# A change to a kernel

A Trainium2 kernel in Tile. Each change is traced through the code before it is run; then its result is given, and at the end why.

## The kernel

This version passes the check below. Lines that stand in the diff are not repeated here, as marked.

~~~python
from contextlib import ExitStack
import concourse.bass as bass
import concourse.tile as tile
from concourse import mybir
# ... lines 5 to 10 stand in the diff
AX = mybir.AxisListType
P = 128
C = 64
D = 512
DH = 1024
# ... lines 16 to 22 stand in the diff
@with_exitstack
def kernel_body(
# ... lines 25 to 30 stand in the diff
    mask_col: bass.AP,
    mask_node: bass.AP,
    W1T: bass.AP,
    b1: bass.AP,
    gamma: bass.AP,
    beta: bass.AP,
    W2T: bass.AP,
    b2: bass.AP,
    w: bass.AP,
    a: bass.AP,
    gW1: bass.AP,
    gb1: bass.AP,
    gW2: bass.AP,
    gb2: bass.AP,
    gW3: bass.AP,
    gb3: bass.AP,
    Wqkv: bass.AP,
    Wout: bass.AP,
    bout: bass.AP,
    out: bass.AP,
):
    nc = tc.nc
    NT = x.shape[0]
    NPAIR = NT // P
# ... lines 55 to 67 stand in the diff
    nc.vector.tensor_add(identc, ident[:, 0:C], ident[:, C:P])
    bones = const.tile([P, 2, C], FP, name="bones")
# ... lines 70 to 191 stand in the diff
            0.0,
# ... lines 193 to 396 stand in the diff
        mx = small.tile([P, 8], FP, name=f"mx_{q}_{p}", tag="mx")
        nc.vector.reduce_max(mx, d, axis=AX.X)
        nc.vector.tensor_sub(d, d, bcast(mx, 8))
        nc.scalar.activation(d, d, AF.Exp)
        sm = small.tile([P, 8], FP, name=f"sum_{q}_{p}", tag="sum")
        nc.vector.reduce_sum(sm, d, axis=AX.X)
        nc.vector.reciprocal(sm, sm)
# ... lines 404 to 508 stand in the diff
    L3_gnn_W_qkv, L3_gnn_W_out, L3_gnn_b_out,
):
    import numpy as np
    import concourse.bacc as bacc
    from concourse.bass_utils import run_bass_kernel_spmd
    N, C_, D_ = np.shape(x)
    n_pair = N // 2
    mask = np.ascontiguousarray(nodemask).view(np.uint8)
# ... lines 517 to 522 stand in the diff
        mask_col=mask.reshape(n_pair, P).T,
        mask_node=mask.T,
        W1T=np.asarray(L0_gnn_W1).T,
        b1=L0_gnn_b1,
        gamma=L0_gnn_gamma,
        beta=L0_gnn_beta,
        W2T=np.asarray(L0_gnn_W2).T,
        b2=L0_gnn_b2,
        w=L1_gnn_w,
        a=L1_gnn_a,
        gW1=L2_gnn_W1,
        gb1=L2_gnn_b1,
        gW2=L2_gnn_W2,
        gb2=L2_gnn_b2,
        gW3=L2_gnn_W3,
        gb3=L2_gnn_b3,
        Wqkv=wqkv.reshape(D, 3 * D),
        Wout=L3_gnn_W_out,
        bout=L3_gnn_b_out,
    )
    nc = bacc.Bacc("TRN2", target_bir_lowering=False, num_devices=1)
    arrays, args = {}, {}
    for name, v in ins.items():
        v = np.ascontiguousarray(v)
        arrays[f"in_{name}_dram"] = v
        args[name] = nc.dram_tensor(
            f"in_{name}_dram", v.shape, mybir.dt.from_np(v.dtype), kind="ExternalInput"
        ).ap()
    args["out"] = nc.dram_tensor("out_0_dram", (N * C, D), FP, kind="ExternalOutput").ap()
    with tile.TileContext(nc) as tc:
        kernel_body(tc, **args)
    r = run_bass_kernel_spmd(nc, [arrays], core_ids=[0])
    return r.results[0]["out_0_dram"].reshape(N, C, D)
~~~

## The check

Each version is built for the chip and then run in the instruction-level simulator with its race detector on. The run must end, and the outputs must be finite and agree with the reference within bounds. A version can fail by a data race, a semaphore race, a deadlock, NaN or inf, wrong values, a read of memory that it has not written, or a refusal by the build. The simulator fills memory that was never written with NaN and refuses most reads of bytes that still belong to an earlier tile. Tile gives a tile its slot at its first write; tiles of one tag take their slots in the order in which the code first writes them, while other ready work may be reordered; a deadlock over slots is found when the kernel is built. The race detector takes semaphore waits and drains, with what follows from them, as order. Queue order serves between TensorE's matmuls and transposes, except in the row-tile case below; on another engine it does not order a compute instruction's write after an earlier compute instruction's read, whatever the distance. It also counts as data races, when nothing orders them, two engines on one PSUM bank and 32-partition quadrant, reads included; two matmuls from different row tiles of one tiling mode into one bank and quadrant; and two Pool instructions in which different Q7 cores both read or both write the same 16 partitions, the cores being counted from each operand's start partition. A wait on an engine's compute instruction covers its earlier compute instructions. Most reads of SBUF or PSUM bytes last written under another tensor's name are refused, padding included.

## Change 1, to the kernel above

~~~diff
--- before.py
+++ after.py
@@ -5,6 +5,7 @@
 from concourse.masks import make_identity
 from concourse._compat import with_exitstack
 FP = mybir.dt.float32
+FR = mybir.dt.float32r
 U8 = mybir.dt.uint8
 AF = mybir.ActivationFunctionType
 ALU = mybir.AluOpType
@@ -16,7 +17,6 @@
 HEADS = 8
 G = 4
 KD = D // P
-KH = DH // P
 EPS = 1e-5
 BIG = 3.4028234663852886e38
 LA = LD = LG = 0.33
@@ -25,6 +25,7 @@
     ctx: ExitStack,
     tc: tile.TileContext,
     x: bass.AP,
+    adj: bass.AP,
     adjT: bass.AP,
     mask_nat: bass.AP,
     mask_grp: bass.AP,
@@ -55,13 +56,24 @@
     NGRP = NPAIR // G
     SCALE = 64 ** -0.5
     const = ctx.enter_context(tc.tile_pool(name="const", bufs=1))
+    bias = ctx.enter_context(tc.tile_pool(name="bias", bufs=1))
+    wts = ctx.enter_context(tc.tile_pool(name="wts", bufs=12))
+    xp = ctx.enter_context(tc.tile_pool(name="xp", bufs=11))
+    k4 = ctx.enter_context(tc.tile_pool(name="k4", bufs=6))
+    k2 = ctx.enter_context(tc.tile_pool(name="k2", bufs=12))
     grp = ctx.enter_context(tc.tile_pool(name="grp", bufs=2))
-    xp = ctx.enter_context(tc.tile_pool(name="xp", bufs=8))
-    work = ctx.enter_context(tc.tile_pool(name="work", bufs=2))
-    small = ctx.enter_context(tc.tile_pool(name="small", bufs=4))
-    ps_mm = ctx.enter_context(tc.tile_pool(name="ps_mm", bufs=2, space=bass.MemoryType.PSUM))
-    ps_gt = ctx.enter_context(tc.tile_pool(name="ps_gt", bufs=2, space=bass.MemoryType.PSUM))
-    ps_pv = ctx.enter_context(tc.tile_pool(name="ps_pv", bufs=2, space=bass.MemoryType.PSUM))
+    small = ctx.enter_context(tc.tile_pool(name="small", bufs=5))
+    dram = ctx.enter_context(tc.tile_pool(name="dram", bufs=1, space=bass.MemoryType.DRAM))
+    psum = ctx.enter_context(tc.tile_pool(name="psum", bufs=8, space=bass.MemoryType.PSUM))
+    def sb2(shape, dt, name):
+        return k2.tile(shape, dt, name=name, tag="k2")
+    def sb4(shape, dt, name):
+        return k4.tile(shape, dt, name=name, tag="k4")
+    def bank(shape, name):
+        return psum.tile(shape, FP, name=name, tag="ps")
+    xd = [
+        [dram.tile([G * P, D], FP, name=f"xd{n}_{q}") for q in range(NGRP)] for n in range(2)
+    ]
     ident = const.tile([P, P], FP, name="ident")
     make_identity(nc, ident)
     identc = const.tile([P, C], FP, name="identc")
@@ -70,122 +82,109 @@
     nc.vector.memset(bones, 0.0)
     nc.vector.memset(bones[0:C, 0, :], 1.0)
     nc.vector.memset(bones[C:P, 1, :], 1.0)
-    ones = const.tile([P, P], FP, name="ones")
-    nc.vector.memset(ones, 1.0)
-    eps_t = const.tile([P, 1], FP, name="eps_t")
-    nc.vector.memset(eps_t, EPS)
-    def load_row(src, n, name, eng):
-        t = const.tile([P, n], FP, name=name)
-        eng.dma_start(out=t, in_=src.partition_broadcast(P))
+    mhalf = const.tile([P, 1], FP, name="mhalf")
+    nc.gpsimd.memset(mhalf, -0.5)
+    def block_diagonal(name):
+        t = const.tile([P, G, 2, C], FP, name=name)
+        nc.gpsimd.memset(t, 0.0)
         return t
-    def load_weight(src, kc, n, name, eng):
-        t = const.tile([P, kc, n], FP, name=name)
-        eng.dma_start(out=t, in_=src.rearrange("(c p) f -> p c f", p=P))
+    abds = [block_diagonal(f"abd{n}") for n in range(3)]
+    ebds = [block_diagonal(f"ebd{n}") for n in range(2)]
+    def load_abd(n, q):
+        t = abds[n % len(abds)]
+        src = adjT[q * 2 * G : (q + 1) * 2 * G].rearrange("(p g) e i -> g e p i", g=2)
+        for g in range(2):
+            nc.sync.dma_start(out=t[g * C : (g + 1) * C, :, g, :], in_=src[g])
         return t
-    def load_group(q):
-        atc = grp.tile([P, G, C], FP, name=f"atc_{q}", tag="atc")
+    def load_compact(src, q, name):
+        t = grp.tile([P, G, C], FP, name=f"{name}_{q}", tag=name)
         nc.sync.dma_start(
-            out=atc,
-            in_=adjT[q * 2 * G : (q + 1) * 2 * G].rearrange("(p g) e i -> (g e) p i", g=2),
+            out=t,
+            in_=src[q * 2 * G : (q + 1) * 2 * G].rearrange("(p g) e i -> (g e) p i", g=2),
         )
+        return t
+    def load_x(src, phase, q):
         xs = []
         for p in range(G):
-            xt = xp.tile([P, D], FP, name=f"x_{q}_{p}", tag="x")
-            t0 = (q * G + p) * P
-            nc.sync.dma_start(out=xt, in_=x[t0 : t0 + P, :])
+            xt = xp.tile([P, D], FP, name=f"x{phase}_{q}_{p}", tag="x")
+            nc.sync.dma_start(out=xt, in_=src[p * P : (p + 1) * P, :])
             xs.append(xt)
-        mj = grp.tile([P, 2 * G, C], U8, name=f"mj_{q}", tag="mj")
-        nc.sync.dma_start(
-            out=mj.rearrange("p g j -> p (g j)"),
-            in_=mask_nat[q].partition_broadcast(P),
-        )
-        mr = grp.tile([P, G, C], U8, name=f"mr_{q}", tag="mr")
-        for g in range(2):
-            nc.sync.dma_start(
-                out=mr[g * C : (g + 1) * C].rearrange("p a i -> p (a i)"),
-                in_=mask_grp[g, q * G * C : (q + 1) * G * C].partition_broadcast(C),
-            )
-        return atc, xs, mj, mr
-    loaded = {0: load_group(0)}
-    w1 = load_weight(W1T, KD, DH, "w1", nc.scalar)
-    b1_bc = load_row(b1, DH, "b1_bc", nc.gpsimd)
-    ga_bc = load_row(gamma, DH, "ga_bc", nc.gpsimd)
-    be_bc = load_row(beta, DH, "be_bc", nc.gpsimd)
-    b2_bc = load_row(b2, D, "b2_bc", nc.gpsimd)
-    w2 = load_weight(W2T, KH, D, "w2", nc.scalar)
-    ww = load_weight(w, KD, D, "ww", nc.gpsimd)
-    gw = [load_weight(t, KD, D, f"gw{n}", nc.scalar) for n, t in enumerate((gW1, gW2, gW3))]
-    gb = [load_row(t, D, f"gb{n}", nc.gpsimd) for n, t in enumerate((gb1, gb2, gb3))]
-    wqkv = load_weight(Wqkv, KD, 3 * D, "wqkv", nc.scalar)
-    wo = load_weight(Wout, KD, D, "wo", nc.gpsimd)
-    bo_bc = load_row(bout, D, "bo_bc", nc.gpsimd)
-    mcol8 = const.tile([P, NPAIR], U8, name="mcol8")
-    nc.gpsimd.dma_start(out=mcol8, in_=mask_col)
-    mcol = const.tile([P, NPAIR], FP, name="mcol")
-    nc.vector.tensor_copy(mcol, mcol8)
-    mi8 = const.tile([P, 2 * NPAIR], U8, name="mi8")
-    for h2 in range(2):
-        nc.gpsimd.dma_start(out=mi8[h2 * C : (h2 + 1) * C], in_=mask_node)
-    mi = const.tile([P, 2 * NPAIR], FP, name="mi")
-    nc.vector.tensor_copy(mi, mi8)
-    wa_bc = const.tile([P, D], FP, name="wa_bc")
-    def make_wa():
-        a_bc = work.tile([P, D], FP, name="a_bc", tag="sm")
-        nc.gpsimd.dma_start(out=a_bc, in_=a.partition_broadcast(P))
-        wa_col = small.tile([P, KD], FP, name="wa_col", tag="wa_col", bufs=1)
-        for c in range(KD):
-            prod = work.tile([P, D], FP, name=f"waprod_{c}", tag="g", bufs=4)
-            nc.vector.tensor_mul(prod, ww[:, c, :], a_bc)
-            nc.vector.reduce_sum(wa_col[:, c : c + 1], prod, axis=AX.X)
-        dg = work.tile([P, KD, P], FP, name="wa_diag", tag="g", bufs=4)
-        for c in range(KD):
-            nc.vector.tensor_scalar_mul(dg[:, c, :], ident, wa_col[:, c : c + 1])
-        wa_ps = ps_gt.tile([P, D], FP, name="wa_ps", tag="gt")
-        nc.tensor.matmul(wa_ps, ones, dg.rearrange("p c d -> p (c d)"), start=True, stop=True)
-        nc.scalar.copy(wa_bc, wa_ps)
-    def layer_norm(t, n, key):
-        k = n // 512
-        st = small.tile([P, k, 6], FP, name=f"st_{key}", tag=f"st{k}")
-        for c in range(k):
-            nc.vector.bn_stats(st[:, c, :], t[:, c * 512 : (c + 1) * 512])
+        return xs
+    def x_rows(q):
+        return x[q * G * P : (q + 1) * G * P, :]
+    def load_row(src, dst):
+        nc.gpsimd.dma_start(out=dst, in_=src.partition_broadcast(P))
+    def prep_weight(src, c0, name, store):
+        hi = wts.tile([P, KD, 512], FR, name=f"{name}_hi", tag="w")
+        lo = wts.tile([P, KD, 512], FR, name=f"{name}_lo", tag="w")
+        store[name] = (hi, lo)
+        sr = src.rearrange("(c p) f -> p c f", p=P)
+        raws = []
+        for h in range(2):
+            raw = sb4([P, 2, 512], FP, f"{name}_raw{h}")
+            nc.scalar.dma_start(out=raw, in_=sr[:, 2 * h : 2 * h + 2, c0 : c0 + 512])
+            raws.append(raw)
+        yield
+        for h in range(2):
+            cs = slice(2 * h, 2 * h + 2)
+            nc.scalar.copy(hi[:, cs, :], raws[h])
+            nc.vector.tensor_sub(lo[:, cs, :], raws[h], hi[:, cs, :].bitcast(FP))
+            yield
+    W = {}
+    def split(ps, shape, key):
+        hi = sb2(shape, FR, f"{key}_hi")
+        lo = sb2(shape, FR, f"{key}_lo")
+        nc.scalar.copy(hi, ps)
+        nc.vector.tensor_sub(lo, ps, hi.bitcast(FP))
+        return hi, lo
+    def rstd(mv, key):
+        rs = small.tile([P, 1], FP, name=f"rs_{key}", tag="rs")
+        nc.gpsimd.tensor_scalar(rs, mv[:, 1:2], EPS, None, ALU.add)
+        nc.gpsimd.tensor_tensor(rs, rs, mhalf, ALU.pow)
+        return rs
+    def layer_norm(t, key):
+        st = small.tile([P, 6], FP, name=f"st_{key}", tag="st")
+        nc.vector.bn_stats(st, t)
         mv = small.tile([P, 2], FP, name=f"mv_{key}", tag="mv")
-        nc.vector.bn_aggr(mv, st.rearrange("p c s -> p (c s)"))
-        rs = small.tile([P, 1], FP, name=f"rs_{key}", tag="rs")
-        nc.scalar.activation(rs, mv[:, 1:2], AF.Sqrt, bias=eps_t)
-        nc.vector.reciprocal(rs, rs)
+        nc.vector.bn_aggr(mv, st)
+        rs = rstd(mv, key)
         nc.vector.tensor_scalar(t, t, mv[:, 0:1], rs, ALU.subtract, ALU.mult)
     def graph_T(src, c0, mat, key):
-        ps = ps_gt.tile([P, 4, P], FP, name=f"gt_{key}", tag="gt")
+        ps = bank([P, 4, P], f"gt_{key}")
         for c in range(4):
             nc.tensor.matmul(
                 ps[:, c, :], src[:, (c0 + c) * P : (c0 + c + 1) * P], mat, start=True, stop=True
             )
-        t = work.tile([P, 4, P], FP, name=f"aT_{key}", tag="aT", bufs=5)
-        nc.scalar.copy(t, ps)
-        return t
-    def project(parts, wt, cols, key):
-        ps = ps_mm.tile([P, 512], FP, name=f"mm_{key}", tag="mm")
-        n = len(parts)
-        for c in range(n):
-            nc.tensor.matmul(ps, parts[c], wt[:, c, cols], start=(c == 0), stop=(c == n - 1))
-        return ps
-    def chunks(t):
-        return [t[:, c, :] for c in range(4)]
+        return split(ps, [P, 4, P], key)
+    def project(ps, parts, wname, first=True, last=True):
+        hi, lo = parts
+        whi, wlo = W[wname]
+        for c in range(4):
+            nc.tensor.matmul(ps, hi[:, c, :], whi[:, c, :], start=first and c == 0, stop=False)
+            nc.tensor.matmul(ps, hi[:, c, :], wlo[:, c, :], start=False, stop=False)
+        for c in range(4):
+            nc.tensor.matmul(ps, lo[:, c, :], whi[:, c, :], start=False, stop=last and c == 3)
     def bcast(t, n):
         return t.unsqueeze(2).to_broadcast([P, n, C])
-    def block_diag(dst, src, n):
-        for p in range(n):
-            nc.vector.tensor_mul(
-                dst[:, p],
-                src[:, p].unsqueeze(1).to_broadcast([P, 2, C]),
-                bones,
-            )
-    def prepare(q):
-        atc, xs, mj, mr = loaded[q]
-        abd = grp.tile([P, G, 2, C], FP, name=f"abd_{q}", tag="abd")
-        block_diag(abd, atc, G)
-        abd_p = [abd[:, p].rearrange("p g i -> p (g i)") for p in range(G)]
-        ht = work.tile([P, G, P], FP, name=f"ht_{q}", tag="ht", bufs=1)
+    def flat(t):
+        return t.rearrange("p g i -> p (g i)")
+    groups = {}
+    ngroup = [0]
+    def prologue0(q):
+        g = groups[0, q] = {}
+        n = ngroup[0]
+        ngroup[0] += 1
+        g["xs"] = load_x(x_rows(q), 0, q)
+        abd = load_abd(n, q)
+        nat = load_compact(adj, q, "nat")
+        wbc = grp.tile([P, G, C], FP, name=f"wbc_{q}", tag="e", bufs=1)
+        for gg in range(2):
+            first = adj[q * 2 * G : (q + 1) * 2 * G, 0, :].rearrange("(p g) e -> g p e", g=2)
+            nc.sync.dma_start(
+                out=wbc[gg * C : (gg + 1) * C], in_=first[gg].partition_broadcast(C)
+            )
+        yield
+        ht = sb2([P, G, P], FP, f"ht_{q}")
         nc.vector.tensor_scalar(
             ht.rearrange("p a t -> p (a t)"),
             abd.rearrange("p a g i -> p (a g i)"),
@@ -193,204 +192,186 @@
             None,
             ALU.not_equal,
         )
-        def guarded_inverse(dst, src, key):
-            gt0 = small.tile([P, G], FP, name=f"gt0_{key}", tag="gt0")
-            nc.vector.tensor_scalar(gt0, src, 0.0, None, ALU.is_gt)
-            safe = small.tile([P, G], FP, name=f"safe_{key}", tag="safe")
-            nc.vector.tensor_mul(safe, src, gt0)
-            nc.vector.tensor_sub(safe, safe, gt0)
-            nc.vector.tensor_scalar_add(safe, safe, 1.0)
-            nc.vector.reciprocal(safe, safe)
-            nc.vector.tensor_mul(dst, safe, gt0)
-        be = small.tile([P, G], FP, name=f"be_{q}", tag="be")
-        nc.vector.reduce_sum(be, ht, axis=AX.X)
-        beinv = small.tile([P, G], FP, name=f"beinv_{q}", tag="beinv")
-        guarded_inverse(beinv, be, f"be_{q}")
-        hb = work.tile([P, G, P], FP, name=f"hb_{q}", tag="pt")
+        sums = small.tile([P, 2, G], FP, name=f"sums_{q}", tag="sums")
+        nc.vector.reduce_sum(sums[:, 0, :], ht, axis=AX.X)
+        nc.vector.scalar_tensor_tensor(nat, nat, 0.0, wbc, ALU.not_equal, ALU.mult)
+        nc.vector.reduce_sum(sums[:, 1, :], nat, axis=AX.X)
+        gt0 = small.tile([P, 2, G], FP, name=f"gt0_{q}", tag="gt0")
+        nc.vector.tensor_scalar(gt0, sums, 0.0, None, ALU.is_gt)
+        inv = small.tile([P, 2, G], FP, name=f"inv_{q}", tag="inv")
+        nc.vector.tensor_mul(inv, sums, gt0)
+        nc.vector.tensor_sub(inv, inv, gt0)
+        nc.vector.tensor_scalar_add(inv, inv, 1.0)
+        nc.vector.reciprocal(inv, inv)
+        nc.vector.tensor_mul(inv, inv, gt0)
+        g["dinv"] = inv[:, 1, :]
+        yield
+        hb = sb2([P, G, P], FP, f"hb_{q}")
+        nc.vector.tensor_mul(hb, ht, inv[:, 0, :].unsqueeze(2).to_broadcast([P, G, P]))
+        ps = bank([P, G, P], f"sps_{q}")
         for p in range(G):
-            nc.vector.tensor_scalar_mul(hb[:, p, :], ht[:, p, :], beinv[:, p : p + 1])
-        s_ps = ps_gt.tile([P, G, P], FP, name=f"sps_{q}", tag="gt")
-        for p in range(G):
-            nc.tensor.matmul(s_ps[:, p, :], ht[:, p, :], hb[:, p, :], start=True, stop=True)
-        sm = grp.tile([P, G, P], FP, name=f"smat_{q}", tag="smat", bufs=1)
-        nc.scalar.copy(sm, s_ps)
-        wcol = small.tile([P, G], FP, name=f"wcol_{q}", tag="wcol")
-        nc.vector.tensor_add(wcol, abd[:, :, 0, 0], abd[:, :, 1, 0])
-        d_ps = ps_gt.tile([P, 2 * G], FP, name=f"dps_{q}", tag="gt")
-        for p in range(G):
-            nc.tensor.matmul(d_ps[:, p : p + 1], ht[:, p, :], wcol[:, p : p + 1], start=True, stop=True)
-            nc.tensor.matmul(d_ps[:, G + p : G + p + 1], abd_p[p], ones[:, 0:1], start=True, stop=True)
-        drow = grp.tile([P, 2 * G], FP, name=f"drow_{q}", tag="drow")
-        nc.vector.tensor_copy(drow, d_ps)
-        dinv = grp.tile([P, G], FP, name=f"dinv_{q}", tag="dinv")
-        guarded_inverse(dinv, drow[:, 0:G], f"d_{q}")
-        return dict(
-            xs=xs, atc=atc, abd=abd_p, sm=sm, dinv=dinv, rowsum=drow[:, G:],
-            mj=mj, mr=mr, ebd={}, r={}, hs={},
-        )
-    def prepare_masks(g, q):
-        neg = grp.tile([P, 2 * G, C], FP, name=f"neg_{q}", tag="neg", bufs=1)
-        nc.vector.tensor_mul(neg, g["mj"], bcast(mi[:, q * 2 * G : (q + 1) * 2 * G], 2 * G))
-        nc.vector.tensor_scalar(neg, neg, BIG, BIG, ALU.mult, ALU.subtract)
-        m2 = work.tile([P, G, C], FP, name=f"m2_{q}", tag="m2", bufs=1)
-        nc.vector.tensor_mul(m2, g["mr"], bcast(mcol[:, q * G : (q + 1) * G], G))
-        adt = grp.tile([P, G, C], FP, name=f"adt_{q}", tag="adt", bufs=1)
-        nc.scalar.activation(adt, g["atc"], AF.Exp, scale=-1.0)
-        nc.vector.tensor_scalar_mul(adt, adt, LD)
-        nc.vector.scalar_tensor_tensor(adt, g["atc"], LG, adt, ALU.mult, ALU.add)
-        nc.vector.tensor_mul(adt, adt, m2)
-        g["neg"], g["adt"] = neg, adt
-    def l0_a(g, q, p):
-        return graph_T(g["xs"][p], 0, g["sm"][:, p, :], f"l0_{q}_{p}")
-    def l0_b(g, q, p, aT):
-        xt, dinv = g["xs"][p], g["dinv"][:, p : p + 1]
-        h = work.tile([P, DH], FP, name=f"h_{q}_{p}", tag="h")
+            nc.tensor.matmul(ps[:, p, :], ht[:, p, :], hb[:, p, :], start=True, stop=True)
+        g["sm"] = grp.tile([P, G, P], FP, name=f"smat_{q}", tag="g2k")
+        nc.scalar.copy(g["sm"], ps)
+    def pair0(q, p):
+        g, key = groups[0, q], f"0_{q}_{p}"
+        xt, s, dinv = g["xs"][p], g["sm"][:, p, :], g["dinv"][:, p : p + 1]
+        aT = graph_T(xt, 0, s, f"a{key}")
+        nc.vector.scalar_tensor_tensor(xt, xt, 2.0, b2_bc, ALU.mult, ALU.add)
+        yield
+        h = sb4([P, DH], FP, f"h{key}")
+        st = small.tile([P, 2, 6], FP, name=f"sth_{key}", tag="sth")
         for n in range(2):
             cols = slice(n * 512, (n + 1) * 512)
-            ps = project(chunks(aT), w1, cols, f"l0w1_{q}_{p}_{n}")
+            ps = bank([P, 512], f"h{key}_{n}")
+            project(ps, aT, f"w1_{n}")
             nc.vector.scalar_tensor_tensor(h[:, cols], ps, dinv, b1_bc[:, cols], ALU.mult, ALU.add)
-        nc.scalar.activation(h, h, AF.Relu)
-        layer_norm(h, DH, f"h_{q}_{p}")
-        nc.vector.tensor_mul(h, h, ga_bc)
-        nc.vector.tensor_add(h, h, be_bc)
-        nc.vector.scalar_tensor_tensor(xt, xt, 2.0, b2_bc, ALU.mult, ALU.add)
-        return h
-    def l0_c(g, q, p, h):
-        s = g["sm"][:, p, :]
-        return chunks(graph_T(h, 0, s, f"l0h0_{q}_{p}")) + chunks(graph_T(h, 4, s, f"l0h1_{q}_{p}"))
-    def l0_d(g, q, p, hT):
-        xt, dinv = g["xs"][p], g["dinv"][:, p : p + 1]
-        ps = project(hT, w2, slice(0, D), f"l0w2_{q}_{p}")
+            nc.scalar.activation(h[:, cols], h[:, cols], AF.Relu)
+            nc.vector.bn_stats(st[:, n, :], h[:, cols])
+            if n == 0:
+                yield
+        mv = small.tile([P, 2], FP, name=f"mvh_{key}", tag="mv")
+        nc.vector.bn_aggr(mv, st.rearrange("p c s -> p (c s)"))
+        rs = rstd(mv, f"h{key}")
+        for n in range(2):
+            cols = slice(n * 512, (n + 1) * 512)
+            nc.vector.scalar_tensor_tensor(
+                h[:, cols], h[:, cols], mv[:, 0:1], ga_bc[:, cols], ALU.subtract, ALU.mult
+            )
+            nc.vector.scalar_tensor_tensor(
+                h[:, cols], h[:, cols], rs, be_bc[:, cols], ALU.mult, ALU.add
+            )
+        yield
+        hTs = [graph_T(h, 0, s, f"h0{key}")]
+        yield
+        hTs.append(graph_T(h, 4, s, f"h1{key}"))
+        yield
+        ps = bank([P, 512], f"y{key}")
+        project(ps, hTs[0], "w2_0", last=False)
+        yield
+        project(ps, hTs[1], "w2_1", first=False)
         nc.vector.scalar_tensor_tensor(xt, ps, dinv, xt, ALU.mult, ALU.add)
-        layer_norm(xt, D, f"l0_{q}_{p}")
-    def l1_sums(g, q, half):
-        key = f"{q}_{half}"
-        s2 = small.tile([P, 2], FP, name=f"s2_{key}", tag="s2")
-        for k in range(2):
-            prod = work.tile([P, D], FP, name=f"xwa_{key}_{k}", tag="g", bufs=4)
-            nc.vector.tensor_mul(prod, g["xs"][2 * half + k], wa_bc)
-            nc.vector.reduce_sum(s2[:, k : k + 1], prod, axis=AX.X)
-        e = work.tile([P, 2, C], FP, name=f"e_{key}", tag="m2", bufs=1)
-        nc.vector.tensor_mul(e, identc.unsqueeze(1).to_broadcast([P, 2, C]), bcast(s2, 2))
-        g["sums"] = s2, e
-    def l1_scores(g, q, half):
-        key = f"{q}_{half}"
-        s2, e = g.pop("sums")
-        ss = ps_gt.tile([P, 2, C], FP, name=f"ss_{key}", tag="gt")
+        layer_norm(xt, key)
+        nc.sync.dma_start(out=xd[0][q][p * P : (p + 1) * P, :], in_=xt)
+    def prologue1(q):
+        g = groups[1, q] = {}
+        n = ngroup[0]
+        ngroup[0] += 1
+        g["xs"] = load_x(xd[0][q], 1, q)
+        abd = load_abd(n, q)
+        ebd = ebds[n % len(ebds)]
+        nat = load_compact(adj, q, "nat")
+        yield
+        s = small.tile([P, G], FP, name=f"s_{q}", tag="s")
+        for p in range(G):
+            junk = sb2([P, D], FP, f"xwa_{q}_{p}")
+            nc.vector.scalar_tensor_tensor(
+                junk, g["xs"][p], 1.0, wa_bc, ALU.mult, ALU.mult, accum_out=s[:, p : p + 1]
+            )
+            if p % 2:
+                yield
+        e = grp.tile([P, G, C], FP, name=f"e_{q}", tag="e", bufs=1)
+        nc.vector.tensor_mul(e, identc.unsqueeze(1).to_broadcast([P, G, C]), bcast(s, G))
+        ss = bank([P, G, C], f"ss_{q}")
         nc.tensor.matmul(
-            ss.rearrange("p a i -> p (a i)"),
-            bones.rearrange("p g j -> p (g j)"),
-            e.rearrange("p a i -> p (a i)"),
-            start=True,
-            stop=True,
+            flat(ss), flat(bones), flat(e), start=True, stop=True
         )
-        t = work.tile([P, 2, C], FP, name=f"t_{key}", tag="t", bufs=1)
-        nc.vector.tensor_add(t, ss, bcast(s2, 2))
+        yield
+        t = grp.tile([P, G, C], FP, name=f"t_{q}", tag="t", bufs=1)
+        nc.vector.tensor_add(t, ss, bcast(s, G))
         nc.scalar.activation(t, t, AF.Tanh, scale=0.125)
+        yield
         nc.vector.scalar_tensor_tensor(t, t, 0.1, t, ALU.mult, ALU.max)
         nc.scalar.activation(t, t, AF.Exp, scale=8.0)
-        nc.vector.tensor_mul(t, t, g["atc"][:, 2 * half : 2 * half + 2])
-        if half == 0:
-            g["ebd_all"] = work.tile([P, G, 2, C], FP, name=f"ebd_{q}", tag="ht", bufs=1)
-        ebd = g["ebd_all"][:, 2 * half : 2 * half + 2]
-        block_diag(ebd, t, 2)
-        for k in range(2):
-            g["ebd"][2 * half + k] = ebd[:, k].rearrange("p g i -> p (g i)")
-    def l1_norm(g, q, half):
-        key = f"{q}_{half}"
-        r_ps = ps_gt.tile([P, 2], FP, name=f"rps_{key}", tag="gt")
-        for k in range(2):
-            nc.tensor.matmul(
-                r_ps[:, k : k + 1], g["ebd"][2 * half + k], ones[:, 0:1], start=True, stop=True
-            )
-        r = small.tile([P, 2], FP, name=f"r_{key}", tag="r")
-        nc.vector.reciprocal(r, r_ps)
-        nc.vector.tensor_mul(r, r, g["rowsum"][:, 2 * half : 2 * half + 2])
-        for k in range(2):
-            g["r"][2 * half + k] = r[:, k : k + 1]
-    def l1_a(g, q, p):
-        return graph_T(g["xs"][p], 0, g["ebd"][p], f"l1_{q}_{p}")
-    def l1_b(g, q, p, aT):
+        yield
+        for gg in range(2):
+            rows = slice(gg * C, (gg + 1) * C)
+            nc.vector.tensor_mul(ebd[rows, :, gg, :], t[rows], abd[rows, :, gg, :])
+        sums = small.tile([P, 2, G], FP, name=f"rsum_{q}", tag="rsum")
+        nc.vector.reduce_sum(sums[:, 0, :], nat, axis=AX.X)
+        nc.vector.tensor_mul(t, t, nat)
+        nc.vector.reduce_sum(sums[:, 1, :], t, axis=AX.X)
+        r = small.tile([P, G], FP, name=f"r_{q}", tag="r")
+        nc.vector.reciprocal(r, sums[:, 1, :])
+        nc.vector.tensor_mul(r, r, sums[:, 0, :])
+        g.update(r=r, abd=abd, ebd=ebd)
+    def pair1(q, p):
+        g, key = groups[1, q], f"1_{q}_{p}"
         xt = g["xs"][p]
-        ps = project(chunks(aT), ww, slice(0, D), f"l1w_{q}_{p}")
-        nc.vector.scalar_tensor_tensor(xt, ps, g["r"][p], xt, ALU.mult, ALU.add)
-        layer_norm(xt, D, f"l1_{q}_{p}")
-    def l2_a(g, q, p, n, h):
-        return graph_T(h, 0, g["abd"][p], f"l2_{q}_{p}_{n}")
-    def l2_b(g, q, p, n, aT):
-        xt = g["xs"][p]
-        ps = project(chunks(aT), gw[n], slice(0, D), f"l2w_{q}_{p}_{n}")
-        if n < 2:
-            h = work.tile([P, D], FP, name=f"g_{q}_{p}_{n}", tag="g", bufs=4)
-            nc.vector.tensor_add(h, ps, gb[n])
-            nc.scalar.activation(h, h, AF.Relu)
-            return h
-        nc.vector.tensor_add(xt, xt, gb[2])
+        abd, ebd = flat(g["abd"][:, p]), flat(g["ebd"][:, p])
+        aT = graph_T(xt, 0, ebd, f"e{key}")
+        yield
+        ps = bank([P, 512], f"e{key}")
+        project(ps, aT, "ww")
+        nc.vector.scalar_tensor_tensor(xt, ps, g["r"][:, p : p + 1], xt, ALU.mult, ALU.add)
+        layer_norm(xt, f"e{key}")
+        yield
+        h = xt
+        for n in range(3):
+            aT = graph_T(h, 0, abd, f"g{n}{key}")
+            if n == 0:
+                nc.vector.tensor_add(xt, xt, gb2_bc)
+            yield
+            ps = bank([P, 512], f"g{n}{key}")
+            project(ps, aT, f"gw{n}")
+            if n < 2:
+                h = sb2([P, D], FP, f"g{n}{key}")
+                nc.vector.tensor_add(h, ps, gb01_bc[:, n * D : (n + 1) * D])
+                nc.scalar.activation(h, h, AF.Relu)
+                yield
         nc.vector.tensor_add(xt, ps, xt)
-        layer_norm(xt, D, f"l2_{q}_{p}")
-        return None
-    def l3_qk(g, q, half):
-        key = f"{q}_{half}"
-        xT = work.tile([P, KD, 2 * P], FP, name=f"xT_{key}", tag="xT", bufs=1)
-        for n in range(2):
-            xt = g["xs"][2 * half + n]
-            ps = ps_gt.tile([P, KD, P], FP, name=f"xtp_{key}_{n}", tag="gt")
-            for c in range(KD):
-                nc.tensor.transpose(ps[:, c, :], xt[:, c * P : (c + 1) * P], ident)
-            nc.scalar.copy(xT[:, :, n * P : (n + 1) * P], ps)
-            nc.vector.tensor_add(xt, xt, bo_bc)
-        qk = []
-        for which in range(2):
-            t = work.tile([P, KD, 2 * P], FP, name=f"qk{which}_{key}", tag=f"qk{which}", bufs=1)
-            for hh in range(2):
-                ps = ps_mm.tile([P, 2, 2 * P], FP, name=f"qkp{which}_{key}_{hh}", tag="mm")
-                for k in range(2):
-                    col = which * D + (2 * hh + k) * P
-                    for c in range(KD):
-                        nc.tensor.matmul(
-                            ps[:, k, :],
-                            wqkv[:, c, col : col + P],
-                            xT[:, c, :],
-                            start=(c == 0),
-                            stop=(c == KD - 1),
-                        )
-                nc.scalar.copy(t[:, 2 * hh : 2 * hh + 2, :], ps)
-            qk.append(t)
-        return xT, qk[0], qk[1]
-    def l3_v(g, q, p, xT):
-        n = p % 2
-        ps = project(
-            [xT[:, c, n * P : (n + 1) * P] for c in range(KD)], wqkv, slice(2 * D, 3 * D), f"v_{q}_{p}"
+        layer_norm(xt, f"g{key}")
+        nc.sync.dma_start(out=xd[1][q][p * P : (p + 1) * P, :], in_=xt)
+    def prologue2(q):
+        g = groups[2, q] = {}
+        g["xs"] = load_x(xd[1][q], 2, q)
+        atc = load_compact(adjT, q, "nat")
+        mj = grp.tile([P, 2 * G, C], U8, name=f"mj_{q}", tag="mj")
+        nc.sync.dma_start(
+            out=mj.rearrange("p g j -> p (g j)"), in_=mask_nat[q].partition_broadcast(P)
         )
-        v = work.tile([P, D], FP, name=f"v_{q}_{p}", tag="v", bufs=2)
-        nc.scalar.copy(v, ps)
-        return v
-    def l3_scores(g, q, p, qT, kT):
-        n = p % 2
-        ps = ps_pv.tile([P, 2, 512], FP, name=f"dot_{q}_{p}", tag="pv")
+        mr = grp.tile([P, G, C], U8, name=f"mr_{q}", tag="mr")
+        for gg in range(2):
+            nc.sync.dma_start(
+                out=mr[gg * C : (gg + 1) * C].rearrange("p a i -> p (a i)"),
+                in_=mask_grp[gg, q * G * C : (q + 1) * G * C].partition_broadcast(C),
+            )
+        yield
+        neg = grp.tile([P, 2 * G, C], FP, name=f"neg_{q}", tag="g2k")
+        nc.vector.tensor_mul(neg, mj, bcast(mi[:, q * 2 * G : (q + 1) * 2 * G], 2 * G))
+        nc.vector.tensor_scalar(neg, neg, BIG, BIG, ALU.mult, ALU.subtract)
+        yield
+        m2 = grp.tile([P, G, C], FP, name=f"m2_{q}", tag="e", bufs=1)
+        nc.vector.tensor_mul(m2, mr, bcast(mcol[:, q * G : (q + 1) * G], G))
+        adt = grp.tile([P, G, C], FP, name=f"adt_{q}", tag="adt")
+        nc.scalar.activation(adt, atc, AF.Exp, scale=-1.0)
+        yield
+        nc.vector.tensor_scalar_mul(adt, adt, LD)
+        nc.vector.scalar_tensor_tensor(adt, atc, LG, adt, ALU.mult, ALU.add)
+        nc.vector.tensor_mul(adt, adt, m2)
+        g.update(neg=neg, adt=adt)
+    def scores(g, q, p, n, qT, kT):
+        pss = [bank([P, 512], f"dot{h2}_{q}_{p}") for h2 in range(2)]
         for hc in range(4):
             for gg in range(2):
                 t0, c0 = n * P + gg * C, (2 * hc + gg) * C
                 for h2 in range(2):
                     rows = slice(h2 * C, (h2 + 1) * C)
                     nc.tensor.matmul(
-                        ps[rows, h2, c0 : c0 + C],
+                        pss[h2][rows, c0 : c0 + C],
                         qT[rows, hc, t0 : t0 + C],
                         kT[rows, hc, t0 : t0 + C],
                         start=True,
                         stop=True,
                     )
-        d = work.tile([P, 8, C], FP, name=f"sm_{q}_{p}", tag="sm")
+        d = sb2([P, 8, C], FP, f"sm_{q}_{p}")
         for h2 in range(2):
             rows = slice(h2 * C, (h2 + 1) * C)
             nc.vector.scalar_tensor_tensor(
                 d[rows].rearrange("p (c g) j -> p c (g j)", g=2),
-                ps[rows, h2, :].rearrange("p (c t) -> p c t", c=4),
+                pss[h2][rows, :].rearrange("p (c t) -> p c t", c=4),
                 SCALE,
-                g["neg"][rows, 2 * p : 2 * p + 2, :]
-                .rearrange("p g j -> p (g j)")
-                .unsqueeze(1)
-                .to_broadcast([C, 4, P]),
+                flat(g["neg"][rows, 2 * p : 2 * p + 2, :]).unsqueeze(1).to_broadcast([C, 4, P]),
                 ALU.mult,
                 ALU.add,
             )
@@ -404,105 +385,239 @@
         nc.vector.tensor_scalar_mul(sm, sm, LA)
         nc.vector.tensor_mul(d, d, bcast(sm, 8))
         return d
-    def l3_attnT(g, q, p, d):
-        ps = ps_gt.tile([P, 8, C], FP, name=f"ptp_{q}_{p}", tag="gt")
+    def attnT(g, q, p, d):
+        ps = bank([P, 8, C], f"ptp_{q}_{p}")
         for hc in range(4):
             nc.tensor.transpose(
-                ps[:, 2 * hc : 2 * hc + 2, :].rearrange("p a i -> p (a i)"),
-                d[:, 2 * hc : 2 * hc + 2, :].rearrange("p a j -> p (a j)"),
-                ident,
-            )
-        pt = work.tile([P, 8, C], FP, name=f"pt_{q}_{p}", tag="pt")
+                flat(ps[:, 2 * hc : 2 * hc + 2, :]), flat(d[:, 2 * hc : 2 * hc + 2, :]), ident
+            )
+        pt = sb2([P, 8, C], FP, f"pt_{q}_{p}")
         nc.vector.tensor_add(pt, ps, g["adt"][:, p].unsqueeze(1).to_broadcast([P, 8, C]))
         return pt
-    def l3_pv(g, q, p, pt, v):
-        ps = ps_pv.tile([P, 2, 512], FP, name=f"pv_{q}_{p}", tag="pv")
+    def attn_v(q, p, pt, v):
+        pss = [bank([P, 4, C], f"pv{gg}_{q}_{p}") for gg in range(2)]
         for hc in range(4):
             for h2 in range(2):
                 hd = 2 * hc + h2
                 for gg in range(2):
                     rows = slice(gg * C, (gg + 1) * C)
                     nc.tensor.matmul(
-                        ps[h2 * C : (h2 + 1) * C, gg, hc * C : (hc + 1) * C],
+                        pss[gg][h2 * C : (h2 + 1) * C, hc, :],
                         v[rows, hd * C : (hd + 1) * C],
                         pt[rows, hd, :],
                         start=True,
                         stop=True,
                     )
-        oT = work.tile([P, 4, P], FP, name=f"oT_{q}_{p}", tag="aT", bufs=5)
+        hi = sb2([P, 4, P], FR, f"oT_{q}_{p}_hi")
+        lo = sb2([P, 4, P], FR, f"oT_{q}_{p}_lo")
         for gg in range(2):
-            nc.scalar.copy(
-                oT[:, :, gg * C : (gg + 1) * C],
-                ps[:, gg, 0 : 4 * C].rearrange("p (c i) -> p c i", i=C),
-            )
-        return oT
-    def l3_out(g, q, p, oT):
-        xt = g["xs"][p]
-        ps = project(chunks(oT), wo, slice(0, D), f"wo_{q}_{p}")
-        nc.vector.tensor_add(xt, ps, xt)
-        layer_norm(xt, D, f"l3_{q}_{p}")
-        t0 = (q * G + p) * P
-        nc.sync.dma_start(out=out[t0 : t0 + P, :], in_=xt)
-    def skewed(first, second):
-        held, done = first(0), []
-        for p in range(G):
-            ahead = first(p + 1) if p + 1 < G else None
-            done.append(second(p, held))
-            held = ahead
-        return done
-    def l0_first(g, q, p):
-        g["hs"][p] = l0_b(g, q, p, l0_a(g, q, p))
-    def layers_0_to_2(g, q):
-        for p in range(G):
-            if p + 1 < G:
-                l0_first(g, q, p + 1)
-            hT = l0_c(g, q, p, g["hs"].pop(p))
-            if p == 2:
-                l1_scores(g, q, 0)
-            l0_d(g, q, p, hT)
-            if q == 0 and p == 0:
-                make_wa()
-            if p % 2:
-                l1_sums(g, q, p // 2)
-        l1_norm(g, q, 0)
-        ts = [l1_a(g, q, p) for p in (0, 1)]
-        l1_b(g, q, 0, ts[0])
-        l1_scores(g, q, 1)
-        l1_b(g, q, 1, ts[1])
-        l1_norm(g, q, 1)
-        ts = [l1_a(g, q, p) for p in (2, 3)]
-        l1_b(g, q, 2, ts[0])
-        l1_b(g, q, 3, ts[1])
-        h = g["xs"]
-        for n in range(3):
-            h = skewed(
-                lambda p, n=n, h=h: l2_a(g, q, p, n, h[p]), lambda p, t, n=n: l2_b(g, q, p, n, t)
-            )
-    def layer_3(g, q):
-        ahead = None
-        for half in range(2):
-            xT, qT, kT = l3_qk(g, q, half)
-            ps = (2 * half, 2 * half + 1)
-            ds = [l3_scores(g, q, p, qT, kT) for p in ps]
-            vs = [l3_v(g, q, p, xT) for p in ps]
-            if half == 1 and q + 1 < NGRP:
-                ahead = prepare(q + 1)
-            pts = [l3_attnT(g, q, p, d) for p, d in zip(ps, ds)]
-            oTs = [l3_pv(g, q, p, pt, v) for p, pt, v in zip(ps, pts, vs)]
-            if ahead is not None:
-                l0_first(ahead, q + 1, 0)
-            for p, oT in zip(ps, oTs):
-                l3_out(g, q, p, oT)
-        return ahead
-    g = prepare(0)
-    l0_first(g, 0, 0)
-    for q in range(NGRP):
-        if q + 1 < NGRP:
-            loaded[q + 1] = load_group(q + 1)
-        prepare_masks(g, q)
-        layers_0_to_2(g, q)
-        g = layer_3(g, q)
-        del loaded[q]
+            t = slice(gg * C, (gg + 1) * C)
+            nc.scalar.copy(hi[:, :, t], pss[gg])
+            nc.vector.tensor_sub(lo[:, :, t], pss[gg], hi[:, :, t].bitcast(FP))
+        return hi, lo
+    def duo2(q, half):
+        g, key = groups[2, q], f"2_{q}_{half}"
+        pairs = (2 * half, 2 * half + 1)
+        xhi = sb4([P, KD, 2 * P], FR, f"xhi{key}")
+        xlo = sb4([P, KD, 2 * P], FR, f"xlo{key}")
+        for n, p in enumerate(pairs):
+            xt = g["xs"][p]
+            ps = bank([P, KD, P], f"xtp{key}_{n}")
+            for c in range(KD):
+                nc.tensor.transpose(ps[:, c, :], xt[:, c * P : (c + 1) * P], ident)
+            cols = slice(n * P, (n + 1) * P)
+            nc.scalar.copy(xhi[:, :, cols], ps)
+            nc.vector.tensor_sub(xlo[:, :, cols], ps, xhi[:, :, cols].bitcast(FP))
+            nc.vector.tensor_add(xt, xt, bo_bc)
+        yield
+        qk = []
+        for which in range(2):
+            whi, wlo = W[("wq", "wk")[which]]
+            t = sb4([P, KD, 2 * P], FP, f"qk{which}{key}")
+            for hh in range(2):
+                ps = bank([P, 2, 2 * P], f"qkp{which}{key}_{hh}")
+                for k in range(2):
+                    f = slice((2 * hh + k) * P, (2 * hh + k + 1) * P)
+                    o = ps[:, k, :]
+                    for c in range(KD):
+                        nc.tensor.matmul(o, whi[:, c, f], xhi[:, c, :], start=(c == 0), stop=False)
+                        nc.tensor.matmul(o, wlo[:, c, f], xhi[:, c, :], start=False, stop=False)
+                    for c in range(KD):
+                        nc.tensor.matmul(
+                            o, whi[:, c, f], xlo[:, c, :], start=False, stop=(c == KD - 1)
+                        )
+                nc.scalar.copy(t[:, 2 * hh : 2 * hh + 2, :], ps)
+                yield
+            qk.append(t)
+        ds, vs = [], []
+        for n, p in enumerate(pairs):
+            ds.append(scores(g, q, p, n, *qk))
+            cols = slice(n * P, (n + 1) * P)
+            ps = bank([P, 512], f"v{key}_{n}")
+            project(ps, (xhi[:, :, cols], xlo[:, :, cols]), "wv")
+            v = sb2([P, D], FP, f"v{key}_{n}")
+            nc.scalar.copy(v, ps)
+            vs.append(v)
+            yield
+        pts = []
+        for p, d in zip(pairs, ds):
+            pts.append(attnT(g, q, p, d))
+            yield
+        oTs = []
+        for p, pt, v in zip(pairs, pts, vs):
+            oTs.append(attn_v(q, p, pt, v))
+            yield
+        for n, (p, oT) in enumerate(zip(pairs, oTs)):
+            xt = g["xs"][p]
+            ps = bank([P, 512], f"wo{key}_{n}")
+            project(ps, oT, "wo")
+            nc.vector.tensor_add(xt, ps, xt)
+            layer_norm(xt, f"{key}_{n}")
+            t0 = (q * G + p) * P
+            nc.sync.dma_start(out=out[t0 : t0 + P, :], in_=xt)
+            if n == 0:
+                yield
+    b2_bc = bias.tile([P, D], FP, name="b2_bc", tag="b2k")
+    bias4 = [bias.tile([P, DH], FP, name=f"bias4_{n}", tag="b4k", bufs=3) for n in range(3)]
+    b1_bc, ga_bc, be_bc = bias4
+    wa_bc = const.tile([P, D], FP, name="wa_bc")
+    mcol = const.tile([P, NPAIR], FP, name="mcol")
+    mi = const.tile([P, 2 * NPAIR], FP, name="mi")
+    def load_masks():
+        mcol8 = const.tile([P, NPAIR], U8, name="mcol8")
+        nc.gpsimd.dma_start(out=mcol8, in_=mask_col)
+        mi8 = const.tile([P, 2 * NPAIR], U8, name="mi8")
+        for h2 in range(2):
+            nc.gpsimd.dma_start(out=mi8[h2 * C : (h2 + 1) * C], in_=mask_node)
+        yield
+        nc.vector.tensor_copy(mcol, mcol8)
+        nc.vector.tensor_copy(mi, mi8)
+    def make_wa():
+        a_bc = sb2([P, D], FP, "a_bc")
+        load_row(a, a_bc)
+        yield
+        wa_col = small.tile([P, KD], FP, name="wa_col", tag="wa_col", bufs=1)
+        raw = sb4([P, 2, 512], FP, "wa_raw")
+        for h in range(2):
+            nc.gpsimd.dma_start(
+                out=raw, in_=w.rearrange("(c p) f -> p c f", p=P)[:, 2 * h : 2 * h + 2, :]
+            )
+            yield
+            for c in range(2):
+                nc.vector.tensor_mul(raw[:, c, :], raw[:, c, :], a_bc)
+            nc.vector.reduce_sum(wa_col[:, 2 * h : 2 * h + 2], raw, axis=AX.X)
+            yield
+        dg = sb2([P, KD, P], FP, "wa_diag")
+        for c in range(KD):
+            nc.vector.tensor_scalar_mul(dg[:, c, :], ident, wa_col[:, c : c + 1])
+        ones = sb2([P, P], FP, "ones")
+        nc.vector.memset(ones, 1.0)
+        ps = bank([P, D], "wa_ps")
+        nc.tensor.matmul(ps, ones, dg.rearrange("p c d -> p (c d)"), start=True, stop=True)
+        nc.scalar.copy(wa_bc, ps)
+        yield
+    def run(gen):
+        for _ in gen:
+            pass
+    side = []
+    def step_side():
+        if side:
+            try:
+                next(side[0])
+            except StopIteration:
+                side.pop(0)
+    def finish(gen):
+        while gen in side:
+            step_side()
+    prologues = [prologue0, prologue1, prologue2]
+    pending = {}
+    def queue_group(ph, q):
+        pending[ph, q] = prologues[ph](q)
+        side.append(pending[ph, q])
+    order = [(ph, q) for ph in range(3) for q in range(NGRP)]
+    units = []
+    for n, (ph, q) in enumerate(order):
+        if ph < 2:
+            for p in range(G):
+                units.append((n, p, lambda ph=ph, q=q, p=p: (pair0, pair1)[ph](q, p)))
+        else:
+            for half in range(2):
+                units.append((n, half, lambda q=q, half=half: duo2(q, half)))
+    NU = [G * NGRP, 2 * G * NGRP]
+    GAP = (2, 2, 6)
+    queue_group(0, 0)
+    finish(pending[0, 0])
+    load_row(b1, b1_bc)
+    load_row(b2, b2_bc)
+    load_row(gamma, ga_bc)
+    load_row(beta, be_bc)
+    run(prep_weight(W1T, 0, "w1_0", W))
+    for args in ((W1T, 512, "w1_1"), (W2T[0:512], 0, "w2_0"), (W2T[512:1024], 0, "w2_1")):
+        gen = prep_weight(*args, W)
+        pending[args[2]] = gen
+        side.append(gen)
+    side.append(make_wa())
+    side.append(load_masks())
+    for args in ((w, 0, "ww"), (gW1, 0, "gw0")):
+        side.append(prep_weight(*args, W))
+    events = {}
+    def at(unit, stage, fn):
+        events.setdefault((unit, stage), []).append(fn)
+    late = {}
+    def after_w1():
+        for args in ((gW2, 0, "gw1"), (gW3, 0, "gw2")):
+            side.append(prep_weight(*args, W))
+        late["gb01"] = bias.tile([P, DH], FP, name="gb01_bc", tag="b4k", bufs=3)
+        late["gb2"] = bias.tile([P, D], FP, name="gb2_bc", tag="b4k", bufs=3)
+        for n, s in enumerate((gb1, gb2)):
+            load_row(s, late["gb01"][:, n * D : (n + 1) * D])
+        load_row(gb3, late["gb2"])
+    def before_p2():
+        for args in ((Wqkv, 0, "wq"), (Wqkv, 512, "wk")):
+            side.append(prep_weight(*args, W))
+        late["bo"] = bias.tile([P, D], FP, name="bo_bc", tag="b2k")
+        load_row(bout, late["bo"])
+    def wv_wo():
+        for args in ((Wqkv, 1024, "wv"), (Wout, 0, "wo")):
+            side.append(prep_weight(*args, W))
+    at(NU[0] - 1, 2, after_w1)
+    at(NU[0] + 8, 0, before_p2)
+    at(NU[1] - 1, 3, wv_wo)
+    active = []
+    nxt, since = 0, 99
+    while nxt < len(units) or active:
+        if nxt < len(units):
+            n, p, make = units[nxt]
+            ph = order[n][0]
+            load = sum((1, 1, 2)[order[units[u][0]][0]] for u, _, _ in active)
+            if since >= GAP[ph] and load + (1, 1, 2)[ph] <= 4:
+                if p == 0:
+                    finish(pending[order[n]])
+                if p == 1 and n + 1 < len(order):
+                    queue_group(*order[n + 1])
+                active.append([nxt, 0, make()])
+                nxt += 1
+                since = 0
+        since += 1
+        for item in list(active):
+            u, stage, gen = item
+            if nxt and u == 0 and stage == 2:
+                finish(pending["w1_1"])
+            if u == 0 and stage == 4:
+                finish(pending["w2_0"])
+                finish(pending["w2_1"])
+            if "gb01" in late:
+                gb01_bc, gb2_bc = late["gb01"], late["gb2"]
+            if "bo" in late:
+                bo_bc = late["bo"]
+            try:
+                next(gen)
+                item[1] += 1
+            except StopIteration:
+                active.remove(item)
+            for fn in events.pop((u, stage), ()):
+                fn()
+            step_side()
 def kernel(
     x, adj, nodemask, L0_gnn_W1, L0_gnn_b1, L0_gnn_gamma, L0_gnn_beta, L0_gnn_W2, L0_gnn_b2,
     L1_gnn_w, L1_gnn_a, L2_gnn_W1, L2_gnn_b1, L2_gnn_W2, L2_gnn_b2, L2_gnn_W3, L2_gnn_b3,
@@ -517,6 +632,7 @@
     wqkv = np.asarray(L3_gnn_W_qkv).reshape(D, HEADS, 3, D // HEADS).transpose(0, 2, 1, 3)
     ins = dict(
         x=np.asarray(x).reshape(N * C, D),
+        adj=np.asarray(adj),
         adjT=np.asarray(adj).transpose(0, 2, 1),
         mask_nat=mask.reshape(n_pair // G, G * P),
         mask_grp=mask.reshape(n_pair, 2, C).transpose(1, 0, 2).reshape(2, n_pair * C),
~~~

### Trace

1. Hunks in order.
- `FR` is added and `KH` dropped. `adj` becomes a new input.
- Pools: `wts` 12, `xp` 11, `k4` 6, `k2` 12, `small` 5, `bias`, a DRAM pool, and one PSUM tag `ps` with 8 slots.
- Setup: `mhalf`, three `abds` and two `ebds`. Weights become FR hi/lo pairs.
- Prologues, `pair0`, `pair1` and `duo2` become generators, with `xd` spilled to DRAM between phases.
- Tail: a stage scheduler with `side`, `events` and `late`. The host passes `adj`.

2. SBUF in bytes per partition.
- `wts` 12 x 8192 = 98304; `xp` 22528; `k4` 24576; `k2` 24576.
- `grp`: nat 2048, e 1024, g2k 4096, t 1024, adt 2048, mj 1024, mr 512 = 11776.
- `bias` 2048 + 12288 = 14336.
- `const` 512 + 256 + 512 + 32 + 6144 + 4096 + 2048 = 13600, plus 15 x NPAIR for the masks.
- `small`: twelve rotating tags, eleven of 32 and one of 64, times 5 = 2080, plus 32.

The total is 211808 + 15 x NPAIR. The Trainium skill's SBUF page gives about 208 KiB usable, 212992 bytes. NPAIR up to about 64 fits. The input size is not printed; 16, 32 or 64 pairs fit.

3. PSUM: every `bank` is at most 2048 bytes, so there are eight banks. Most are filled and drained in one stage. `y` is held from `project(ps, hTs[0], "w2_0", last=False)` to the next stage. Scores take two. No stage pins eight.

4. Weight slots. First fill: w1_0, w1_1, w2_0, w2_1, ww, gw0 = 12 slots. Can gw1 be blocked by a later reader of w1? `at(NU[0] - 1, 2, after_w1)` fires after `next(gen)` of stage 2. The `pair0` stages are 0 aT, 1 w1_0, 2 w1_1 and norm, 3 hT0, 4 hT1, 5 w2_0, 6 w2_1. All w1, b1, ga and be reads precede it. `before_p2` at unit NU[0]+8 comes with at most four active units, so the w2 and b2 readers are gone. `wv_wo` fires after stage 3 of the last `pair1`, which is the gw0 projection, with ww at stage 1. Each refill follows the last read of what it replaces.

5. `k4`, six slots. A duo takes xhi/xlo at stage 0, qk0 at 1, qk1 at 3, and its last reads are at stage 6. Do two duos need eight? `GAP` 6 launches the next at iteration 6, and the older item runs stage 6 first in `list(active)`. Peak is four, plus two raws for a weight = 6. In phase 0 `h` lives over stages 1 to 4 with gap 2, so two, plus two raws or one `wa_raw`. No cycle.

6. `k2`, twelve slots. Phase 0 at an even iteration has stages 6, 4, 2, 0: hT1 2, hT0+hT1 4, aT 2, aT 2, at most ten before releases. After A's last stage it is 8. The side work adds ht and hb, or dg and ones, once A has released. Side generators run one at a time. Phase 2 holds at most six for the older duo at stage 9, while the younger holds none. This fits.

7. `xp`, eleven slots. At p=1 of group n the active units are p2, p3 of n-1 and p0, p1 of n. Next-group loading gives 2 + 4 + 4 = 10. In phase 2 it is 4 + 4.

8. `g2k`, two slots. sm of n+1 is written at the third `next` of `prologue0`. In the launch iteration the side steps follow p2, p3 and p0. p3 of n-1 is then at stage 4, its last use of sm, before the third step. Safe by one step. neg and adt follow a duo of n-1 that is already past its reads.

9. Persistent block diagonals. `t = abds[n % len(abds)]`: loading n+1 can meet only n and n-1, which are other buffers modulo 3. `ebds` uses modulo 2: ebd n+1 overwrites n-1, which is read only at `pair1` stage 0, passed by then. Off-diagonal zeros come from the memset, and writes touch only `[:, g, :]` on rows of g. Same tile names are kept, so ordering is tracked.

10. Reads before writes. w1_1 and w2 are flushed by `finish` at stages 2 and 4. ww, gw0, wa and the masks sit ahead of the later prologues in the FIFO. gw1 needs three side steps before unit NU[0] stage 5, and gets two or more per iteration. wv begins at stage 3 of unit NU[1]-1 and is read at duo stage 5, at least eight iterations later, likewise. wq and wk are ahead of `prologue2`. Would `xd[0][0]` be read early? `prologue1(0)` is queued at unit 4(NGRP-1)+1. With NGRP 2, unit 3 would not have stored yet; with NGRP 3 or more it has. The group count is in an omitted input definition, so this stays an uncertainty. `gb01_bc` and `bo_bc` are bound from `late` before use.

11. Mathematics. nat[i,e] is adj[i,e] and wbc is adj[0,e], so the row sum of `(nat != 0) * wbc` equals the old `ht` matmul with wcol. Scores t depend on s_e + s_i, symmetric, so summing `t * nat` per row equals the old column sum of ebd, and the nat sum equals rowsum. The LayerNorm refactor `(h - mean) * gamma`, then `* rs + beta`, is equal. `rstd` is (var + EPS)^-0.5, with a positive base.

12. Precision. hi is written as FR, and lo is raw minus the stored hi through `bitcast(FP)`. The three products hi·hi, hi·lo and lo·hi leave out only lo·lo. Both matmul operands are FR in each. `start` occurs once per bank group in `project`. In qkp the k=1 `start` clears bits after the k=0 group is complete; the Trainium skill's PSUM page says bits, not data, are cleared.

13. Row tiles. Score rows h2 go to `pss[h2]` and attn_v rows gg to `pss[gg]`, so different row tiles use separate banks. After `nc.scalar.copy(hi, ps)` the Vector subtraction reads hi, which orders the two PSUM readers.

14. Engine legality. The Pool ops in `rstd` touch only SBUF: mv, rs, mhalf. `ALU.pow` as a two-tensor Pool op is not settled by the Trainium skill. Vector two-input ops start in matching partitions, ebd/t/abd `rows` included. FR outputs are 4-byte. DMAs keep partitions in dim 0, and none casts.

15. Forecast. No certain fault was met. The remaining doubts are the group count, the thin space margin and the Pool `pow`. The riskiest access is the `smat`/`k4` reuse at exactly full slots, closed by older units running first in `for item in list(active)` and by `GAP = (2, 2, 6)`. A pass is expected.

Verdict before the run: it passes the check (chance of passing: 77 in 100).

### Result

The version passed the check.

## Why change 1 passed

A near version was refused by the build:

~~~text
ValueError: Not enough space for pool "small" with 2.46875 kb per partition, max_allocated=0 in MemoryType.SB. There was 0.125 kb per partition left
  Pool allocated at kernel.py:65
  line 669, in kernel: kernel_body(tc, **args)
~~~

From that version to this one:

~~~diff
--- before.py
+++ after.py
@@ -61,7 +61,7 @@
     xp = ctx.enter_context(tc.tile_pool(name="xp", bufs=11))
     k4 = ctx.enter_context(tc.tile_pool(name="k4", bufs=6))
-    k2 = ctx.enter_context(tc.tile_pool(name="k2", bufs=13))
+    k2 = ctx.enter_context(tc.tile_pool(name="k2", bufs=12))
     grp = ctx.enter_context(tc.tile_pool(name="grp", bufs=2))
-    small = ctx.enter_context(tc.tile_pool(name="small", bufs=6))
+    small = ctx.enter_context(tc.tile_pool(name="small", bufs=5))
     dram = ctx.enter_context(tc.tile_pool(name="dram", bufs=1, space=bass.MemoryType.DRAM))
     psum = ctx.enter_context(tc.tile_pool(name="psum", bufs=8, space=bass.MemoryType.PSUM))
~~~

The tightest place is SBUF. The near version's `small` pool with `bufs=6` holds twelve rotating tags, eleven of 32 bytes and `sth` of 64, plus the single `wa_col`: 6 x 416 + 32 = 2528 bytes. That is the message's 2.46875 kb, and 128 bytes were left. With `bufs=12` on `k2`, one 2048-byte slot returns, so 2176 bytes stand before `small`. With `bufs=5`, `small` needs 2112 and 64 bytes remain. By this arithmetic, either cut alone would be refused: 2528 exceeds 2176, and 2112 exceeds 128 (not run). The rule, that every pool must fit in what earlier pools leave, comes from the message.

The smaller pools must still feed the interleaving. `for item in list(active)` runs older units first. `if since >= GAP[ph] and load + (1, 1, 2)[ph] <= 4` limits overlap, so four `pair0` units at stages 6, 4, 2 and 0 need ten `k2` tiles. In the duos, `GAP` 6 lets an older unit issue its last q/k reads before the younger asks for `xhi` and `xlo`, leaving two of six `k4` slots for raw weights. `after_w1`, `before_p2` and `wv_wo` refill weight slots only after their last readers are issued.

On a chip. No chip run of this version is shown, and a pass in the simulator leaves that open.

The trace in hindsight. Step 2 decided it. Its 2080 + 32 for `small` agrees with the near message once five is replaced by six: 2496 + 32 = 2528. The result settles the open doubts of steps 2, 10 and 14 for this build and simulator: the masks fit, `xd` was written before its loads for these inputs, and `ALU.pow` on Pool was accepted. The group count in steps 2 and 10 rested on an input size that is not printed. Step 3 gave no full bank count behind "No stage pins eight", and step 6 left out phase 1. There `pair1` at stages 6, 4, 2 and 0 holds four split pairs and two `h` tiles, ten in all.

To carry over. When a change widens interleaving through shared pool tags, add every tag times its `bufs` in bytes against what earlier pools leave, then count live tiles at the stages that the launch gap makes coincide.
